# A change to a kernel

A Trainium2 kernel in raw Bass. Each change is traced through the code before it is run; then its result is given, and at the end why.

## The inputs

From the reference program:

~~~python
kernel_name = 'mk_seq_preln_d2_jaxref_r8_25b8b1'
~~~

The reference program's inputs, by name, type and shape:

~~~text
L0_attn_x: float32 [8, 512, 128]
L0_attn_Wq: float32 [128, 128]
L0_attn_bq: float32 [128]
L0_attn_Wk: float32 [128, 128]
L0_attn_bk: float32 [128]
L0_attn_Wv: float32 [128, 128]
L0_attn_bv: float32 [128]
L0_attn_W1: float32 [128, 128]
L0_attn_b1: float32 [128]
L0_attn_W2: float32 [512, 128]
L0_attn_b2: float32 [512]
L0_attn_W3: float32 [128, 512]
L0_attn_b3: float32 [128]
L0_ffn_W_r: float32 [128, 128]
L0_ffn_W_k: float32 [128, 128]
L0_ffn_W_v: float32 [128, 128]
L0_ffn_mu_r: float32 [128]
L0_ffn_mu_k: float32 [128]
L1_attn_ln1_g: float32 [128]
L1_attn_ln1_b: float32 [128]
L1_attn_wq: float32 [128, 128]
L1_attn_wk: float32 [128, 128]
L1_attn_wv: float32 [128, 128]
L1_attn_wo: float32 [128, 128]
L1_attn_ln2_g: float32 [128]
L1_attn_ln2_b: float32 [128]
L1_attn_cms_w1: float32 [3, 128, 512]
L1_attn_cms_b1: float32 [3, 512]
L1_attn_cms_w2: float32 [3, 512, 128]
L1_attn_cms_b2: float32 [3, 128]
L1_ffn_integration_weight: float32 [128]
L1_ffn_mu: float32 [128]
L1_ffn_router_w1: float32 [128, 32]
L1_ffn_router_b1: float32 [32]
L1_ffn_router_w2: float32 [32, 8]
L1_ffn_router_b2: float32 [8]
L1_ffn_halt_w1: float32 [128, 32]
L1_ffn_halt_b1: float32 [32]
L1_ffn_halt_w2: float32 [32, 1]
L1_ffn_halt_b2: float32 [1]
L1_ffn_expert_w1: float32 [8, 256, 64]
L1_ffn_expert_b1: float32 [8, 64]
L1_ffn_expert_w2: float32 [8, 64, 384]
L1_ffn_expert_b2: float32 [8, 384]
L1_ffn_shared_w1: float32 [256, 64]
L1_ffn_shared_b1: float32 [64]
L1_ffn_shared_w2: float32 [64, 384]
L1_ffn_shared_b2: float32 [384]
L1_ffn_shared_weight: float32 []
L1_ffn_refine_w1: float32 [128, 256]
L1_ffn_refine_b1: float32 [256]
L1_ffn_refine_w2: float32 [256, 128]
L1_ffn_refine_b2: float32 [128]
~~~

## The kernel

This version passes the check below. Parts that the changes do not touch are left out, as marked.

~~~python
import numpy as np
import concourse.bass as bass
from concourse import mybir
from contextlib import ExitStack
F32 = mybir.dt.float32
F32R = mybir.dt.float32r
BF16 = mybir.dt.bfloat16
U32 = mybir.dt.uint32
I32 = mybir.dt.int32
ALU = mybir.AluOpType
ACT = mybir.ActivationFunctionType
AXX = mybir.AxisListType.X
# ... lines 13 to 45 left out
    return out, at
EARLY_AT, EARLY_N = columns(EARLY)
FIRST_N = EARLY_AT["w1"][1]
LATE_AT, LATE_N = columns(LATE)
SEMAPHORES = """
w_first w_fold w_folded w_early w_late row_in0 row_in1 row_in2 row_in3 out_done
st_a0 st_a1 st_a2 st_a3 st_a4 st_b st_c ln_var ln_sd ln_rs
x_var x_sd x_rs a1_tr a1_xt a1_mm a1_ev a1_sq a1_nrm a1_rn
a2_qk a2_xb a2_tq a2_tk a2_qT a2_kT a2_s a2_E a2_o a2_rc a2_on a2_to a2_ql a2_kl a2_h1 a2_hl a2_w2 a2_h2 a2_w3 a2_x
b_om b_xn b_tr b_xT b_tk b_xr b_xk b_r b_k b_rs b_kr b_ka b_o b_ot b_x
c1_x1 c1_hn c1_tr c1_hT c1_mm c1_tok c1_q c1_qT c1_m c1_M c1_kv c1_in c1_qm c1_red c1_yin c1_y c1_ty c1_yT c1_wo c1_xp
w_split c3_xc c3_xn c3_xa c3_xb c3_tr c3_hT c3_h c3_uhi c3_w1 c3_g c3_w2 c3_w2e
k_sw p_set z_fill
r_xn r_y r_xa r_tr r_xT r_h r_g r_l r_v r_one
so_oh so_pf so_v so_pos
sc0 sc1 g_in0 g_in1 g_in2 g_in3 y_out0 y_out1 back0 back1 back2 back3
xs0 xs1 xs2 xs3 wa0 wa1 wa2 wa3
p_t p_h p_q a_x a_g a_t a_l v_b v_c v_el v_up
f_t f_x f_1 f_g f_2 e_t e_x b_split v_x
""".split()
HSEQ = NSEQ // 2
TURNED_EARLY = (2, 4)
RANK_BANK = (0, 3)
LOGIT_BANK = (5, 0)
ROUTED = (5, 10)
RANKED = 8
FIRST_E = 4
HT = NT // 2
TILES_H = 40
PHASES = ((0, 1), (1, 1), (0, 2), (1, 2))
STAGES = (("S", 0, 1, 0, 4), ("E", 0, 1, 0, 10), ("S", 1, 1, 0, 2), ("E", 1, 1, 0, 10), ("S", 1, 1, 2, 4),
          ("S", 0, 2, 0, 4), ("E", 0, 2, 0, 10), ("S", 1, 2, 0, 4), ("E", 1, 2, 0, 10))
Z_FILLS = 17
GROUPS = []
for _kind, _h, _it, _from, _to in STAGES:
    GROUPS += [(_kind, _h, _it, _i) for _i in range(_from, _to)]
NG = len(GROUPS)
def unit_count(g):
    return 1 if GROUPS[g][0] == "E" and GROUPS[g][2] == 1 else 2
def turned_in(g):
    return GROUPS[g][0] == "E" or GROUPS[g][2] == 2
UNIT_AT = [sum(unit_count(v) for v in range(g)) for g in range(NG + 1)]
EXP_AT = [sum(GROUPS[v][0] == "E" for v in range(g)) for g in range(NG + 1)]
HID_AT = [sum(turned_in(v) for v in range(g)) for g in range(NG + 1)]
TURNED_G = [g for g in range(NG) if turned_in(g)]
PART_AT = [sum(GROUPS[v][2] for v in range(g) if turned_in(v)) for g in range(NG + 1)]
CHAIN_AT = [sum((0, 2, 4)[GROUPS[v][2]] + 2 * (GROUPS[v][0] == "S") for v in range(g)) for g in range(NG + 1)]
EXP_G = [g for g in range(NG) if GROUPS[g][0] == "E"]
SHARED_G = {GROUPS[g][1:]: g for g in range(NG) if GROUPS[g][0] == "S"}
def last_group(ph):
    return max(g for g in range(NG) if GROUPS[g][1:3] == PHASES[ph])
AHEAD = 3
def with_b(t):
    return t + AHEAD if t + AHEAD < NSEQ else None
VAR_AT, SCALE_AT = {}, {}
for _what, _s in [("v", 0), ("v", 1), ("s", 0), ("v", 2), ("s", 1)] + [x for _s in range(2, NSEQ) for x in (("s", _s), ("v", _s + 1))]:
    (VAR_AT if _what == "v" else SCALE_AT)[_s] = 3 * len(VAR_AT) + len(SCALE_AT)
STATS_B, STATS_C = {}, {}
for _t in range(-AHEAD, NSEQ + 1):
    if _t >= 1:
        STATS_C[_t - 1] = 2 * NSEQ + len(STATS_B) + len(STATS_C) + 1
    if with_b(_t) is not None:
        STATS_B[with_b(_t)] = 2 * NSEQ + len(STATS_B) + len(STATS_C) + 1
LATE_STARTS = (16, 32, 46)
def dve_parts(g):
    if not turned_in(g) or g == FIRST_E or any(f <= g < f + 3 for f in LATE_STARTS) or GROUPS[g - 5][0] == "S" or GROUPS[g][2] == 2:
        return ()
    return (GROUPS[g][2] - 1,)
V_PART_AT = [sum(len(dve_parts(v)) for v in range(g)) for g in range(NG + 1)]
A_PART_AT = [PART_AT[g] - V_PART_AT[g] for g in range(NG + 1)]
def turn_steps(s):
    if s < FIRST_E:
        f = FIRST_E
        return [], [("T", f), ("T", f + 1), ("H", f), ("T", f + 2), ("H", f + 1)] if s == f - 1 else []
    turned = lambda g: g < NG and turned_in(g)
    middle = [("H", s + 2)] if turned(s + 2) and s + 2 not in LATE_STARTS and s + 1 not in LATE_STARTS else []
    end = [("T", s + 3)] if turned(s + 3) and s + 3 not in LATE_STARTS and s + 2 not in LATE_STARTS else []
    if s + 2 in LATE_STARTS:
        end = [("T", s + 2)]
    if s + 1 in LATE_STARTS:
        middle = [("H", s + 1)]
        end = [("T", s + 2), ("H", s + 2), ("T", s + 3)]
    return middle, end
UPDATE_STEPS = (0, 1, 1, 2, 3, 4, 4, 5, 6, 6, 7, 8, 9, 10, 11, 11)
SOFT_TOP = 30.0
SORT_N = 16
B_PARTS = 10
UPDATES = {}
for _ph, _at in ((0, 16), (1, 30), (2, 45)):
    for _m in range(HT):
        UPDATES.setdefault(_at + (_m // 2 if _ph == 2 else UPDATE_STEPS[_m]), []).append((_ph, _m))
def slot_tiles(g):
    return TILES - 1 if GROUPS[g][3] == TILES_H // TILES - 1 else TILES
def by_slots(g):
    return GROUPS[g][0] == "E" and GROUPS[g][1:3] != PHASES[3]
def result_buffer(g):
    return g % 2 if GROUPS[g][1:3] != PHASES[3] else g % 4
def stored(a, g):
    return sum(16 for v in range(g) if by_slots(v) and v % 2 == a)
def sent_back(a, g):
    return sum(16 * slot_tiles(v) for v in range(g) if GROUPS[v][0] == "E" and not by_slots(v) and v % 4 == a)
def need(eng, sem, value):
    if not isinstance(value, int) or value > 0:
        eng.wait_ge(sem, value)
def settle(eng, S):
    eng.wait_ge(S["row_in0"], 16)
def pairs(eng, body):
    body(0)
    with eng.Fori(1, NSEQ // 2) as pair:
        body(pair * 2)
def pairs_more(eng, body):
    body(0, True)
    with eng.Fori(1, NSEQ // 2 - 1) as pair:
        body(pair * 2, True)
    body(NSEQ - 2, False)
def pairs_ends(eng, body):
    body(0)
    with eng.Fori(1, NSEQ // 2 - 1) as pair:
        body(pair * 2)
    body(NSEQ - 2)
MOST, LAST = slice(0, NT - 2 * TILES), slice(NT - 2 * TILES, NT)
def build(nc, x, early, late, experts, seconds, out):
    with ExitStack() as ctx:
        S = {n: ctx.enter_context(nc.semaphore(n)) for n in SEMAPHORES}
        def sb(name, shape, dt=F32):
            return ctx.enter_context(nc.sbuf_tensor(name, shape, dt))
        PS = ctx.enter_context(nc.psum_tensor("PS", [P, 8, 512], F32))
        X = sb("X", [P, NT, P])
        MV = sb("MV", [P, 2, NT, 2])
        RS = sb("RS", [P, 2, NT])
        SD = sb("SD", [P, NT])
        small = sb("small", [P, 512])
        WL = sb("WL", [P, LATE_N])
        KEEP_N, TEMP_N = 20400, 22600
        with nc.sbuf_tensor("KEEP_R", [P, KEEP_N], F32R) as KEEP_R, nc.sbuf_tensor("TEMP_R", [P, TEMP_N], F32R) as TEMP_R:
            pass
        KEEP = sb("KEEP", [P, KEEP_N])
        TEMP = sb("TEMP", [P, TEMP_N])
        LX = sb("LX", [P, 6 * SEQ + P + 2 * TILES_H])
        def cut(region, at):
            pos = [at]
            def take(*shape):
                n = int(np.prod(shape))
                ap = region[:, pos[0]:pos[0] + n]
                pos[0] += n
                assert pos[0] <= region.shape[1], (pos[0], region.shape)
                if len(shape) == 2:
                    ap = ap.rearrange("p (a b) -> p a b", a=shape[0])
                elif len(shape) == 4:
                    ap = ap.rearrange("p (a b c d) -> p a b c d", a=shape[0], b=shape[1], c=shape[2])
                elif len(shape) == 3:
                    ap = ap.rearrange("p (a b c) -> p a b c", a=shape[0], b=shape[1])
                return ap
            return take
        WE = TEMP[:, 0:EARLY_N]
        def we(name):
            a, z = EARLY_AT[name]
            return WE[:, a:z]
        def wl(name):
            a, z = LATE_AT[name]
            return WL[:, a:z]
        ident = we("ident")
        sm = cut(small, 0)
        stat = sm(2, TILES, 6)
        mvt = sm(2, TILES, 2)
        v1 = sm(NT)
        so = cut(small, 96)
        ssq = sm(NT, 2)
        rnorm = sm(NT, 2)
        recip = sm(2, TILES)
        om_r, om_k = sm(1), sm(1)
        RSD = sm(2, NT)
        rs2 = RSD[:, 1, :]
        nmr = sm(NT)
# ... lines 220 to 320 left out
        def q_bank(g, u):
            return 4 + 2 * ((UNIT_AT[g] + u) % 2)
# ... lines 323 to 341 left out
        def _(sp):
# ... lines 343 to 389 left out
            def load_tokens(m):
                if m == 0:
                    for a in range(4):
                        sp.wait_ge(BACK[a], sent_back(a, NG))
# ... lines 394 to 397 left out
            is_e = lambda g: 0 <= g < NG and GROUPS[g][0] == "E"
            for s in range(-1, NG + 2):
# ... lines 400 to 416 left out
        def _(pool):
# ... lines 418 to 620 left out
            for s in range(last_group(2) + 1, NG + 2):
                if s - 2 > last_group(2) and GROUPS[s - 2][0] == "E":
                    slots_back(s - 2)
                for ph, m in UPDATES.get(s, ()):
# ... lines 625 to 627 left out
        def _(dve):
# ... lines 629 to 936 left out
            dve.tensor_copy(triB, wl("before"))
# ... lines 938 to 967 left out
            def copy_b(g, u):
                dve.wait_ge(S["p_q"], UNIT_AT[g] + u + 1)
                dve.tensor_copy(BC[:, g % 4, q_tiles(g, u)], q_part(g, u, 0, P)).then_inc(S["v_b"], 1)
# ... lines 971 to 980 left out
            def elements(g):
# ... lines 982 to 990 left out
                dve.wait_ge(S["a_t"], UNIT_AT[g + 1])
# ... lines 992 to 1066 left out
            for s in range(1, NG + 2):
                if s < NG:
# ... lines 1069 to 1071 left out
                if s < NG:
# ... lines 1073 to 1086 left out
                for ph, m in UPDATES.get(s, ()):
# ... lines 1088 to 1106 left out
        def _(act):
# ... lines 1108 to 1230 left out
                    x1(s - 1)
            project(0, 0)
            for t in range(NSEQ):
                k, s = t % 2, with_b(t)
                if t + 1 < NSEQ:
                    project(t + 1, 1 - k)
                if t > 0 and t + 2 < NSEQ:
                    b_root(t + 2)
                if s is not None:
                    b_copies(s)
                if t + 2 < NSEQ:
                    x1(t + 2)
                if s is not None:
                    b_gates(s)
                if t > 0:
                    turned(t - 1, 1 - k)
                if t == HSEQ + 2:
                    second_root(0)
            turned(NSEQ - 1, 1)
            second_root(1)
            act.wait_ge(S["w_late"], 16)
            act.activation(swc, wl("shw"), ACT.Tanh, scale=0.5).then_inc(S["k_sw"], 1)
            def c3_turned(b, k):
                t = b + k
                act.wait_ge(S["c3_tr"], t + 1)
                need(act, S["c3_h"], t - 1)
                need(act, S["c3_w1"], 12 * b - 4 + 4 * k)
                act.activation(hTr[:, k, 0], PS[:, k, :], ACT.Identity, scale=we("ln2_g"), bias=we("ln2_b"))
                act.activation(d_hT[:, k], PS[:, k, :], ACT.Identity, scale=we("ln2_g"), bias=we("ln2_b"))\
                    .then_inc(S["c3_hT"], 1)
            def c3_gelu(b, lev, k):
                need(act, S["c3_w2"], 3 * b + 2 * lev + k - 1)
                for c in range(HC):
                    act.wait_ge(S["c3_w1"], 12 * b + 8 * lev + 4 * k + c + 1)
                    bias = we("cb1")[:, 4 * lev + c:4 * lev + c + 1]
                    act.activation(d_G[:, k, SEQ * c:SEQ * (c + 1)], PS[:, 2 + c, :], ACT.Gelu_apprx_tanh, bias=bias)\
                        .then_inc(S["c3_g"], 1)
            def half_root(h):
                part = slice(HT * h, HT * (h + 1))
                act.wait_ge(S["ln_var"], 12 + h)
                act.activation(SD[:, part], v1[:, part], ACT.Sqrt).then_inc(S["ln_sd"], 1)
            def r_evacuate(t, part):
                act.wait_ge(S["r_tr"], t + 1)
                if t == HSEQ:
                    act.wait_ge(S["r_h"], HSEQ)
                act.activation(xTs[:, t % 2, part], PS[:, t % 2, :], ACT.Copy).then_inc(S["r_xT"], 1)
            def r_gelu(t):
                act.wait_ge(S["r_h"], t + 1)
                act.activation(HS[:, t], PS[:, t if t < HSEQ else 2 + t % 2, :], ACT.Gelu, bias=wl("gb")).then_inc(S["r_g"], 1)
            for b in range(0, NSEQ, 2):
                if b not in TURNED_EARLY:
                    c3_turned(b, 0)
                    c3_turned(b, 1)
                for lev in range(LEVELS):
                    for k in (0, 1):
                        if b == HSEQ and lev == LEVELS - 1:
                            r_evacuate(2 * k, k)
                            r_evacuate(2 * k + 1, k)
                        c3_gelu(b, lev, k)
                        if lev == LEVELS - 1 and b + 2 in TURNED_EARLY:
                            c3_turned(b + 2, k)
                    if b == HSEQ and lev == 0:
                        half_root(0)
                if b == HSEQ:
                    for t in range(HSEQ):
                        r_gelu(t)
            half_root(1)
            act.preload_act_table_set("gelu_and_others")
            def shares(h):
                part = slice(HT * h, HT * (h + 1))
                act.wait_ge(S["r_v"], ROUTED[h] - 1)
                act.activation(th[:, part], dd[:, part], ACT.Tanh, scale=0.5).then_inc(S["k_sw"], 1)
            def soft(b):
                act.preload_act_table_set("natural_log_exp_and_others")
                act.wait_ge(S["v_b"], UNIT_AT[2 * b + 2])
                need(act, S["v_el"], 2 * b - 2)
                raw = BC[:, 2 * (b % 2):2 * (b % 2) + 2].rearrange("p g j d -> p g (j d)")
                act.activation(AB[b % 2], raw, ACT.Exp).then_inc(S["a_l"], 1)
                act.wait_ge(S["a_l"], 2 * b + 1)
                act.activation(AB[b % 2], AB[b % 2], ACT.Ln, bias=1.0).then_inc(S["a_l"], 1)
                act.preload_act_table_set("gelu_and_others")
            def gates(g, u):
                kind, h, it, i = GROUPS[g]
                act.wait_ge(S["v_b"], UNIT_AT[g] + u + 1)
                need(act, S["v_el"], g - 3)
                a, z = (P, P + 1 + it * P) if kind == "S" else (P, P + it * P)
                o = 0 if kind == "S" else 1
                act.activation(TG[:, g % 4, q_tiles(g, u), o:o + z - a], q_part(g, u, a, z), ACT.Tanh, scale=0.5)\
                    .then_inc(S["a_t"], 1)
            def hidden_gelu(g):
                kind, h, it, i = GROUPS[g]
                x, e = HID_AT[g], EXP_AT[g]
                act.wait_ge(S["p_h"], x + 1)
                bank = 2 + x % 2
                if kind == "E":
                    if e >= 3:
                        act.wait_ge(S["p_q"], UNIT_AT[EXP_G[e - 3] + 1])
                    for j in range(TILES):
                        half = slice(EHID * (j % 2), EHID * (j % 2 + 1))
                        last = act.activation(hT[half, e % 3, P * j:P * (j + 1)], PS[half, bank, P * j:P * (j + 1)],
                                              ACT.Gelu, bias=W1[half, e % 4, j, 0:1])
                else:
                    act.wait_ge(S["p_q"], UNIT_AT[SHARED_G[(1 - h, 2 - (1 - h), i)] + 1])
                    last = act.activation(HS[0:96, hs_slot(g)], PS[0:96, bank, :], ACT.Gelu, bias=wl("gb")[0:96])
                last.then_inc(S["a_g"], 1)
            def turned(g):
                kind, h, it, i = GROUPS[g]
                x = HID_AT[g]
                for part in range(it):
                    if part in dve_parts(g):
                        continue
                    act.wait_ge(S["p_t"], PART_AT[g] + part + 1)
                    need(act, S["p_h"], x - 1)
                    if part == 0:
                        bank = x % 2 if it == 1 else 0
                        last = act.activation(xTs[:, x % 2, 0], PS[:, bank, :], ACT.Identity, bias=wl("mu"))
                    else:
                        last = act.activation(xTs[:, x % 2, 1], PS[:, 1, :], ACT.Copy, scale=20.0)
                    last.then_inc(S["a_x"], 1)
            for s in range(NG + 1):
                middle, end = turn_steps(s)
                if s % 2 == 0 and s >= 2:
                    soft(s // 2 - 1)
                if s < NG:
                    gates(s, 0)
                if s == 1:
                    r_gelu(HSEQ + 2)
                for what, g in middle:
                    hidden_gelu(g)
                if s < NG and unit_count(s) == 2:
                    gates(s, 1)
                if s == 0:
                    shares(0)
                    r_evacuate(HSEQ, 0)
                    r_evacuate(HSEQ + 1, 0)
                    r_gelu(HSEQ)
                    r_evacuate(HSEQ + 2, 1)
                    r_gelu(HSEQ + 1)
                    r_evacuate(HSEQ + 3, 1)
                if s == 1:
                    r_gelu(HSEQ + 3)
                if s == 3:
                    shares(1)
                for what, g in end:
                    if what == "T":
                        turned(g)
                    else:
                        hidden_gelu(g)
            def f_evacuate(f):
                act.wait_ge(S["f_t"], f + 1)
                need(act, S["f_1"], 2 * (f - 1))
                act.activation(xTs[:, f % 2, 0], PS[:, f % 2, :], ACT.Identity, bias=wl("mu")).then_inc(S["f_x"], 1)
            def f_gelu(f):
                need(act, S["f_2"], f - 1)
                for c in (0, 1):
                    act.wait_ge(S["f_1"], 2 * f + c + 1)
                    act.activation(rf[:, f % 2, SEQ * c:SEQ * (c + 1)], PS[:, 2 + c, :], ACT.Gelu, bias=wl("fb1")[:, c:c + 1])\
                        .then_inc(S["f_g"], 1)
            for f in range(HSEQ + 1):
                if f < HSEQ:
                    f_evacuate(f)
                if f > 0:
                    f_gelu(f - 1)
            for f in range(HSEQ, NSEQ):
                f_evacuate(f)
                f_gelu(f)
        @block.tensor
        def _(pe):
# ... lines 1399 to 1666 left out
                    pe.wait_ge(S["c3_g"], 12 * b + 8 * lev + 4 * k + 4)
                    for j in range(TILES):
                        for c in range(HC):
                            last = pe.matmul(PS[:, 6 + k, P * j:P * (j + 1)],
                                             d_G[:, k, SEQ * c + P * j:SEQ * c + P * (j + 1)],
                                             w2[:, P * c:P * (c + 1)], start=c == 0, stop=c == HC - 1)
                last.then_inc(S["c3_w2"], 1)
            def r_turn(t):
                pe.wait_ge(S["r_xn"], t + 1)
                need(pe, S["r_xT"], t - 1)
                turn_tiles(t % 2, xnb[t], eye).then_inc(S["r_tr"], 1)
            def r_hidden(t):
                first = t < HSEQ
                pe.wait_ge(S["r_xT"], max(t + 1, t + 3 if t < 2 else 0) if first else t + 1)
                if first:
                    if t >= 2:
                        pe.wait_ge(S["c3_g"], 12 * HSEQ + 8 * (LEVELS - 1) + 4 + t - 1)
                else:
                    need(pe, S["r_g"], t - 1)
                pe.matmul(PS[:, t if first else 2 + t % 2, :], wl("gA"), xTs[:, t % 2, t // 2 % 2],
                          start=True, stop=True).then_inc(S["r_h"], 1)
            def r_logits(t):
                pe.wait_ge(S["r_g"], t + 1)
                bank, at = LOGIT_BANK[t // HSEQ], 32 * (t % HSEQ)
                if t == HSEQ:
                    pe.wait_ge(S["r_xT"], NSEQ)
                    pe.wait_ge(S["so_pos"], 1)
                for j in range(TILES):
                    last = pe.matmul(PS[:, bank, at + 8 * j:at + 8 * j + 8], HS[:, t, P * j:P * (j + 1)], wl("rw2"),
                                     start=True, stop=True)
                last.then_inc(S["r_l"], 1)
            def r_ranks(h):
                pe.wait_ge(S["so_oh"], h + 1)
                width, bank = (2 * HT + 1) * EXPERTS, RANK_BANK[h]
                pe.matmul(PS[:, bank, 0:width], triB, oh[:, h].rearrange("p i e -> p (i e)"), start=True, stop=False)
                for i in range(2 * HT):
                    last = pe.matmul(PS[:, bank, EXPERTS * (i + 1):width].rearrange("p (i e) -> p i e", e=EXPERTS), onesB,
                                     oh[:, h, i:i + 1].to_broadcast([P, 2 * HT - i, EXPERTS]), start=False, stop=i == 2 * HT - 1)
                last.then_inc(S["so_pf"], 1)
            for b in range(0, NSEQ, 2):
                routing, sorting = b == HSEQ, b == NSEQ - 2
                early, ahead = b in TURNED_EARLY, b + 2 in TURNED_EARLY
                if not early:
                    c3_turn(b, 0)
                    c3_turn(b, 1)
                if sorting:
                    for t in range(HSEQ):
                        r_logits(t)
                for lev in range(LEVELS):
                    if lev > 0 or not early:
                        c3_first(b, lev, 0)
                    if routing and lev == 2:
                        r_turn(2)
                        r_turn(3)
                    if lev == 2 and ahead:
                        c3_turn(b + 2, 0)
                    c3_first(b, lev, 1)
                    if sorting and lev == 0:
                        r_ranks(0)
                    if lev == 2 and ahead:
                        c3_turn(b + 2, 1)
                    c3_second(b, lev, 0)
                    if routing and lev == 2:
                        for t in range(HSEQ):
                            r_hidden(t)
                    if lev == 2 and ahead:
                        c3_first(b + 2, 0, 0)
                    c3_second(b, lev, 1)
                    if routing and lev == 1:
                        r_turn(0)
                        r_turn(1)
            pe.wait_ge(S["so_pos"], 1)
            def seconds_of(h, i):
                row = te2[0:1, h, TILES * i:TILES * (i + 1)]
                return nc.values_load_multi_w_load_instructions(row, engines=[mybir.EngineType.PE], min_val=0, max_val=(EXPERTS - 1) * 768,
                                                                skip_runtime_bounds_check_because="clamped to the last expert")[1]
            def g_control(g, u, at):
                kind, h, it, i = GROUPS[g]
                q, e = UNIT_AT[g] + u, EXP_AT[g]
                bank = q_bank(g, u)
                if q == 1:
                    pe.wait_ge(S["c3_w2e"], 3 * NSEQ)
                need(pe, S["a_t"], q - 1)
                if kind == "S":
                    if it == 1:
                        pe.wait_ge(S["r_one"], h + 1)
                    else:
                        pe.wait_ge(S["a_g"], HID_AT[g] + 1)
                    n = P + 1 + it * P
                    for j in (0, 1):
                        col = P * (2 * u + j)
                        last = pe.matmul(PS[:, bank + j, 0:n], HS[:, hs_slot(g), col:col + P], wl("sw2")[:, 0:n], start=True, stop=True)
                else:
                    pe.wait_ge(S["a_g"], HID_AT[g] + 1)
                    if u == 0:
                        pe.wait_ge(S["w_late"], 32)
                        pe.wait_ge(S["so_v"], SORT_N * h + 11)
                        at = seconds_of(h, i)
                    n = P * (1 + it)
                    tl = q_tiles(g, u)
                    for j in range(tl.start, tl.stop):
                        o = q_part(g, u, 0, n)[:, j - tl.start]
                        last = pe.matmul(o, hT[:, e % 3, P * j:P * (j + 1)], EW2[:, 384 * (j % 2):][:, bass.ds(at[j], n)],
                                         start=True, stop=True)
                last.then_inc(S["p_q"], 1)
                return at
            def g_hidden(g):
                kind, h, it, i = GROUPS[g]
                x, e = HID_AT[g], EXP_AT[g]
                bank = 2 + x % 2
                need(pe, S["a_x"], A_PART_AT[g + 1])
                need(pe, S["v_x"], V_PART_AT[g + 1])
                if x < 2:
                    pe.wait_ge(S["r_g"], NSEQ)
                if x == 1:
                    pe.wait_ge(S["so_v"], SORT_N + RANKED)
                need(pe, S["a_g"], x - 1)
                if kind == "E":
                    pe.wait_ge(WA[e % 4], 64 * (e // 4 + 1))
                    for pair in (0, 2):
                        for a in range(it):
                            for j in (pair, pair + 1):
                                part, side = slice(P * j, P * (j + 1)), EHID * (j % 2)
                                last = pe.matmul(PS[side:side + EHID, bank, part], W1[:, e % 4, j, 1 + EHID * a:1 + EHID * (a + 1)],
                                                 xTs[:, x % 2, a, part], start=a == 0, stop=a == it - 1)
                else:
                    pe.matmul(PS[0:96, bank, :], wl("gA")[:, 0:96], xTs[:, x % 2, 0], start=True, stop=False)
                    last = pe.matmul(PS[0:96, bank, :], wl("g1v"), xTs[:, x % 2, 1], start=False, stop=True)
                last.then_inc(S["p_h"], 1)
            def g_turn(g):
                kind, h, it, i = GROUPS[g]
                x, e = HID_AT[g], EXP_AT[g]
                if x < 2:
                    pe.wait_ge(S["r_xT"], NSEQ)
                if x == 0:
                    pe.wait_ge(S["r_v"], ROUTED[0] + 1)
                ahead = g if it == 2 or x == 0 else TURNED_G[x - 1]
                need(pe, S["a_x"], A_PART_AT[ahead])
                need(pe, S["v_x"], V_PART_AT[ahead])
                if kind == "E":
                    pe.wait_ge(XSL[e % 4], 16 * (e // 4 + 1))
                    src = XS[:, e % 7]
                else:
                    pe.wait_ge(S["v_up"], 2 * (HT * h + TILES * (i + 1)))
                    src = tiles(YV2, HSEQ * h + i)
                for part in range(it):
                    bank = x % 2 if it == 1 else part
                    turn_tiles(bank, src[:, :, P * part:P * (part + 1)], eye).then_inc(S["p_t"], 1)
            for s in range(NG):
                middle, end = turn_steps(s)
                at = g_control(s, 0, None)
                if s == 1:
                    r_hidden(HSEQ + 2)
                for what, g in middle:
                    g_hidden(g)
                if unit_count(s) == 2:
                    g_control(s, 1, at)
                if s == 0:
                    r_turn(HSEQ)
                    r_turn(HSEQ + 1)
                    r_hidden(HSEQ)
                    r_turn(HSEQ + 2)
                    r_hidden(HSEQ + 1)
                    r_turn(HSEQ + 3)
                if s == 1:
                    r_hidden(HSEQ + 3)
                    for t in range(HSEQ, NSEQ):
                        r_logits(t)
                if s == 3:
                    r_ranks(1)
                for what, g in end:
                    if what == "T":
                        g_turn(g)
                    else:
                        g_hidden(g)
            def f_turn(f):
                need(pe, S["f_x"], f - 1)
                if f < 2:
                    pe.wait_ge(S["a_x"], A_PART_AT[NG])
                    pe.wait_ge(S["v_x"], V_PART_AT[NG])
                pe.wait_ge(S["v_up"], 2 * (2 * HT + TILES * (f + 1)))
                turn_tiles(f % 2, tiles(Y1, f), eye).then_inc(S["f_t"], 1)
            def f_first(f):
                pe.wait_ge(S["f_x"], f + 1)
                if f == 0:
                    pe.wait_ge(S["a_g"], HID_AT[NG])
                for c in (0, 1):
                    need(pe, S["f_g"], 2 * (f - 1) + c + 1)
                    pe.matmul(PS[:, 2 + c, :], wl("fw1")[:, P * c:P * (c + 1)], xTs[:, f % 2, 0], start=True, stop=True)\
                        .then_inc(S["f_1"], 1)
            def f_second(f):
                if f == 0:
                    pe.wait_ge(S["b_split"], B_PARTS)
                if f < 4:
                    pe.wait_ge(S["a_t"], UNIT_AT[NG])
                need(pe, S["e_t"], f - 3)
                pe.matmul(PS[:, 4 + f % 4, :].rearrange("p (j d) -> p j d", j=TILES), ones[0:65],
                          parts[0:65].unsqueeze(1).to_broadcast([65, TILES, P]), start=True, stop=False)
                pe.wait_ge(S["f_g"], 2 * f + 2)
                for j in range(TILES):
                    for c in (0, 1):
                        at = SEQ * c + P * j
                        last = pe.matmul(PS[:, 4 + f % 4, P * j:P * (j + 1)], rf[:, f % 2, at:at + P], wl("fw2")[:, P * c:P * (c + 1)],
                                         start=False, stop=(j, c) == (TILES - 1, 1))
                last.then_inc(S["f_2"], 1)
            for f in range(HSEQ + 2):
                if f < HSEQ:
                    f_turn(f)
                if 0 < f <= HSEQ:
                    f_first(f - 1)
                if f >= 2:
                    f_second(f - 2)
            f_turn(4)
            f_first(4)
            f_turn(5)
            f_first(5)
            f_second(4)
            f_turn(6)
            f_first(6)
            f_turn(7)
            f_second(5)
            f_first(7)
            f_second(6)
            f_second(7)
def pack_early(i):
    a = np.zeros((P, EARLY_N), np.float32)
    def put(name, v):
        s, z = EARLY_AT[name]
        v = np.asarray(v).reshape(-1, z - s) if np.ndim(v) != 1 or z - s > 1 else np.asarray(v)[:, None]
        a[:v.shape[0] if v.shape[0] > 1 else P, s:z] = v
    put("ident", np.eye(P, dtype=np.float32))
    put("cent", np.eye(P, dtype=np.float32) - np.float32(1 / P))
    put("tril", np.triu(np.ones((P, P), np.float32)))
    put("blockdiag", np.kron(np.eye(HEADS, dtype=np.float32), np.ones((HD, HD), np.float32)))
    put("wqkv", np.concatenate([i["L0_attn_Wq"].T, i["L0_attn_Wk"].T, i["L0_attn_Wv"]], 1))
    put("bqkv", np.concatenate([np.broadcast_to(i["L0_attn_bq"], (P, P)), np.broadcast_to(i["L0_attn_bk"], (P, P)),
                                np.broadcast_to(i["L0_attn_bv"][:, None], (P, P))], 1))
    put("w1", i["L0_attn_W1"].T)
    put("b1", i["L0_attn_b1"])
    put("w2", i["L0_attn_W2"].T)
    put("b2", i["L0_attn_b2"].reshape(HC, P).T)
    put("w3", i["L0_attn_W3"].T.reshape(HC, P, P).transpose(1, 0, 2).reshape(P, 512))
    put("b3", i["L0_attn_b3"][None])
    put("wr", i["L0_ffn_W_r"].T)
    put("wk", i["L0_ffn_W_k"].T)
    put("wv", i["L0_ffn_W_v"].T)
    for n in ("mu_r", "mu_k"):
        put(n, i["L0_ffn_" + n])
    for n in ("ln1_g", "ln1_b", "ln2_g", "ln2_b"):
        put(n, i["L1_attn_" + n])
    put("lqkv", np.concatenate([i["L1_attn_wq"], i["L1_attn_wk"], i["L1_attn_wv"]], 1))
    put("lwo", i["L1_attn_wo"])
    put("cw1", i["L1_attn_cms_w1"].transpose(1, 0, 2).reshape(P, LEVELS * 512))
    put("cb1", i["L1_attn_cms_b1"].reshape(LEVELS * HC, P).T)
    put("cw2", i["L1_attn_cms_w2"].reshape(LEVELS, HC, P, P).transpose(2, 0, 1, 3).reshape(P, LEVELS * 512))
    put("cb2", i["L1_attn_cms_b2"].T)
    put("cb2row", i["L1_attn_cms_b2"][LEVELS - 1][None])
    return a
def pack_late(i):
    a = np.zeros((P, LATE_N), np.float32)
    def put(name, v, row=0, col=0):
        s, z = LATE_AT[name]
        a[row:row + v.shape[0], s + col:s + col + v.shape[1]] = v
    f = {n[len("L1_ffn_"):]: v for n, v in i.items() if n.startswith("L1_ffn_")}
    everywhere = lambda v: np.broadcast_to(v, (P, v.shape[-1]))
    put("lident", np.eye(P, dtype=np.float32))
    put("iota", everywhere(np.arange(EXPERTS, dtype=np.float32)))
    put("thr", everywhere(P * np.arange(16, dtype=np.float32)))
    put("upto", everywhere(np.tril(np.ones((8, 8), np.float32)).reshape(-1)))
    put("iota40", everywhere(np.arange(TILES_H, dtype=np.float32)))
    put("before", np.triu(np.ones((P, P), np.float32), 1))
    put("gA", np.concatenate([f["shared_w1"][:P], f["halt_w1"], f["router_w1"]], 1))
    put("gb", np.concatenate([f["shared_b1"], f["halt_b1"], f["router_b1"]])[:, None])
    put("g1v", f["shared_w1"][P:])
    put("rw2", f["router_w2"], 96)
    put("rb2", everywhere(f["router_b2"]))
    bga = lambda v: np.concatenate([v[:, P:2 * P], v[:, 2 * P:], v[:, 0:P]], 1)
    for row, v in ((0, bga(f["shared_w2"])), (96, bga(f["shared_b2"][None]))):
# ... lines 1945 to 1989 left out
~~~

## The check

Each version is built for the chip and then run in the instruction-level simulator with its race detector on. The run must end, and the outputs must be finite and agree with the reference within bounds. A version can fail by a data race, a semaphore race, a deadlock, NaN or inf, wrong values, a read of memory that it has not written, or a refusal by the build. The simulator fills memory that was never written with NaN and refuses most reads of bytes that still belong to an earlier tile.

## Change 1, to the kernel above

~~~diff
--- before.py
+++ after.py
@@ -1311,7 +1311,7 @@
                 act.preload_act_table_set("gelu_and_others")
             def gates(g, u):
                 kind, h, it, i = GROUPS[g]
-                act.wait_ge(S["v_b"], UNIT_AT[g] + u + 1)
+                act.wait_ge(S["p_q"], UNIT_AT[g] + u + 1)
                 need(act, S["v_el"], g - 3)
                 a, z = (P, P + 1 + it * P) if kind == "S" else (P, P + it * P)
                 o = 0 if kind == "S" else 1
@@ -1747,6 +1747,7 @@
                 if q == 1:
                     pe.wait_ge(S["c3_w2e"], 3 * NSEQ)
                 need(pe, S["a_t"], q - 1)
+                need(pe, S["v_b"], q - 1)
                 if kind == "S":
                     if it == 1:
                         pe.wait_ge(S["r_one"], h + 1)
@@ -1859,6 +1860,7 @@
                     pe.wait_ge(S["b_split"], B_PARTS)
                 if f < 4:
                     pe.wait_ge(S["a_t"], UNIT_AT[NG])
+                    pe.wait_ge(S["v_b"], UNIT_AT[NG])
                 need(pe, S["e_t"], f - 3)
                 pe.matmul(PS[:, 4 + f % 4, :].rearrange("p (j d) -> p j d", j=TILES), ones[0:65],
                           parts[0:65].unsqueeze(1).to_broadcast([65, TILES, P]), start=True, stop=False)
~~~

### Trace

1. Hunk 1: in ACT `gates`, the wait on `S["v_b"]` (DVE's copy of this unit finished) becomes `S["p_q"]` (PE's matmuls of this unit finished). It concerns the control banks 4 to 7 and the tile TG. Hunk 2: PE `g_control` gains `need(pe, S["v_b"], q - 1)` before rewriting those banks. Hunk 3: PE `f_second` gains `wait_ge(S["v_b"], UNIT_AT[NG])` for f < 4, before rewriting banks 4 to 7.

2. Hunk 1, data dependency. `gates` reads `q_part(g, u, a, z)`, with a = P, and writes TG. The values come from matmuls that end in `last.then_inc(S["p_q"], 1)`. Unit q raises p_q to q + 1, and the new wait asks `UNIT_AT[g] + u + 1`, the same number. The increment sits on the last matmul, and matmuls complete in program order. The operands are therefore written before ACT reads them. BC, the target of `copy_b`, is not read by `gates`, so no value is missing.

3. Do TG slots keep their protection? `need(act, S["v_el"], g - 3)` is unchanged, with slot g % 4. For g = 4 it asks v_el ≥ 1, so the reader of slot 0 is covered to the same degree as before.

4. Bank reuse on PE. `q_bank` returns 4, 6, 4, 6 for q = 0, 1, 2, 3. At q = 2 PE rewrites banks 4 and 5, and needs a_t ≥ 1 and now v_b ≥ 1. Formerly a_t ≥ 1 implied v_b ≥ 1. Now the second wait restores that implication directly. At q = 0 and 1 the value is at most 0 and `need` emits nothing, as for a_t. A middle unit, q = 20, needs both at 19, which covers unit 18 in its bank pair.

5. Tail. `f_second(0..3)` rewrites banks 4, 5, 6, 7. Both counters must reach `UNIT_AT[NG]`, the total of units. From f = 4 on `need(pe, S["e_t"], f - 3)` governs; PE's earlier waits persist in its own order. Tail reuse is closed by the added line.

6. Could the new waits hang? `copy_b` waits only p_q ≥ its own unit + 1 in its visible line, and formerly `gates` could not raise a_t before that copy. Each v_b count now asked by PE was already required through a_t. The new graph asks nothing stronger. The left-out DVE lines place `copy_b`, but the same placement fed the old chain.

7. Other users of the implication from a_t to v_b: `elements`, on DVE, waits `a_t` ≥ `UNIT_AT[g + 1]`. `soft` keeps its own v_b wait before reading BC. Whether a left-out line leans on the implication cannot be seen.

8. Now the two readers against each other. DVE: `dve.wait_ge(S["p_q"], UNIT_AT[g] + u + 1)`, then `tensor_copy` of `q_part(g, u, 0, P)`. ACT: the same wait on the same value, then an activation over `q_part(g, u, a, z)`. Are these in different banks? For an S group, PE writes `PS[:, bank + j, 0:n]` with n = P + 1 + it * P, that is 257 or 385 columns per tile. Columns 0:128 are DVE's part and 128:n ACT's, both inside `bank + j`.

9. For an E group PE writes `o = q_part(g, u, 0, n)[:, j - tl.start]` in one matmul of 256 or 384 columns. One matmul output cannot leave a bank, so columns 0:128 and 128:n of a tile share a bank there too. The body of `q_part` is left out, but this follows for both kinds. The partitions are all 128 on both sides, so every quadrant overlaps.

10. Does any wait separate the two reads? First trip, q = 0: p_q reaches 1, DVE's copy becomes ready and ACT's tanh becomes ready. ACT no longer waits v_b ≥ 1, and the visible `copy_b` waits for no a_t of this unit. The same holds at a middle unit and at the last. DVE may lag behind other work in one trip, but no semaphore keeps it out of ACT's read. The PE waits of hunks 2 and 3 order only the next writer after both.

11. Are two reads harmless? The Trainium skill's PSUM page says no: ScalarE and VectorE on one bank × quadrant at once raise `PSUM_COLLISION`, reads against reads and disjoint columns included, and colliding readers mostly get wrong data. The removed v_b wait was what serialised them.

12. Weighing. Value readiness, TG, bank reuse and progress all close. The unordered ACT and DVE reads of banks 4 to 7 stay open from unit 0 onwards, on nearly every unit. A PSUM bank conflict is expected to be reported first; the remaining doubt is whether the detector pairs two reads.

Verdict before the run: it fails with a data race (chance of passing: 15 in 100).

### Result

The version failed with a data race.

~~~text
PsumBankConflict: PSUM bank conflict (core 0): Activation READ(PS) and the earlier DVE READ(PS) both use PSUM bank 4, partitions 0-31, and nothing orders them: the earlier instruction is DVE instruction #730 and engine Activation is only synchronized with DVE instructions through #729.
Prior Instruction I-4311 : DVE TensorCopy wait:S[p_q]>=1 out=[dt.float32@TEMP_set+19488:[[22600, 128], [1, 256]]] in=[dt.float32@PS_set+2048:[[4096, 128], [512, 2], [1, 128]]]  update:S[v_b]++1
Current Instruction I-6642 : ACT Activation wait:S[p_q]>=1 out=[dt.float32@TEMP_set+15376:[[22600, 128], [257, 2], [1, 129]]] in=[dt.float32@PS_set+2176:[[4096, 128], [512, 2], [1, 129]], 0, 0.5, 0] func=ActivationFunctionType.Tanh  update:S[a_t]++1
~~~

## Trying a fix

Steps 8 to 11 found this fault. The message's pair is unit 0: DVE's `tensor_copy` in `copy_b` (I-4311) and ACT's Tanh in `gates` (I-6642), each behind only `p_q` >= 1, both reading PSUM bank 4. A repair must order them; making `copy_b` wait for `a_t` lets `gates` keep its `p_q` wait.

~~~diff
--- before.py
+++ after.py
@@ -968,4 +968,5 @@
             def copy_b(g, u):
                 dve.wait_ge(S["p_q"], UNIT_AT[g] + u + 1)
+                dve.wait_ge(S["a_t"], UNIT_AT[g] + u + 1)
                 dve.tensor_copy(BC[:, g % 4, q_tiles(g, u)], q_part(g, u, 0, P)).then_inc(S["v_b"], 1)
             def views(g):
~~~

Unit q's tanh raises `a_t` to q + 1, exactly what its copy now awaits, so the bank reads are ordered; the PE waits on `v_b` still protect reuse. `soft` asks only for copies whose gates come earlier on ACT. The new risk is a cycle: `gates` needs `v_el` and follows `shares`, so left-out DVE lines must not place those producers after the copy; likely they do not. A left-out reader may also have relied on `a_t` implying `v_b`. Chance of passing: 77 in 100.

The patched version passed the check.

The run confirms the order tanh, then copy, and that the left-out lines form no cycle with it; the patched version was not run on a chip. The patch cures the fault and keeps the change's `p_q` wait; it orders each unit's two reads the other way round from the original, where the copy came first. The forecast guessed at left-out DVE lines. Its "follows `shares`" is false for group 0: `shares(0)` comes after both its gates. No run tested hunks 2 and 3 alone.

## Why change 1 failed

The rule is the PSUM page's in the Trainium skill: ScalarE and VectorE must not access one bank × quadrant at once, reads against reads and disjoint columns included. Before the change, `copy_b` raised v_b on completion and `gates` waited for it, so the tanh started after the copy.

A chip would be harmed if the reads overlap: the page measures `PSUM_COLLISION` and mostly wrong data for colliding readers. This kernel was not run on a chip.

The trace in hindsight. The verdict was right, and steps 8 to 11 decided it. The counts hold: S widths 257 and 385, E widths 256 and 384, and q = 20 needing 19. Step 9 inferred the shared bank without the body of `q_part`; the message confirms it for unit 0, an S group, while E groups rest on the inference. Step 12's doubt is settled: the detector does pair two reads. Step 7's doubt, left open by the first run, is answered by the patched version as far as the check reaches: there too a_t does not imply v_b, and no left-out line failed for it.

To carry over. When a wait between VectorE and ScalarE readers of PSUM is replaced by each waiting on the producer, check whether the two touch one bank and quadrant, in whatever columns: the old wait may be what kept the two reads apart, even with no data passing between them.
